# A change to a kernel

A Trainium2 kernel in Tile. Each change is traced through the code before it is run; then its result is given, and at the end why.

## The kernel

This version passes the check below. Parts that the changes do not touch are left out, as marked.

~~~python
import math
from contextlib import ExitStack, contextmanager
import concourse.bass as bass
import concourse.tile as tile
from concourse import mybir
from concourse._compat import with_exitstack
from concourse.bass import ds, ts
from concourse.masks import make_identity
F32 = mybir.dt.float32
F32R = mybir.dt.float32r
AF = mybir.ActivationFunctionType
ALU = mybir.AluOpType
# ... lines 13 to 20 left out
def kernel_body(
# ... lines 22 to 25 left out
    b1: bass.AP,
# ... lines 27 to 31 left out
    ba: bass.AP,
# ... lines 33 to 51 left out
):
    nc = tc.nc
    P = 128
    N, C, S = x.shape
    CR = w1T.shape[1]
    NT = S // P
    IC = 512
    NIC = S // IC
    NP = NT // 2
    H, D = 16, 8
    NPAIR = H // 2
    QB = 2 * IC
    NQB = S // QB
    QT = QB // P
    NF = f1T.shape[1] // P
    TG = 4
    NTG = NT // TG
    SC = IC // N
    const = ctx.enter_context(tc.tile_pool(name="const", bufs=1))
    small = ctx.enter_context(tc.tile_pool(name="small", bufs=2))
    once = ctx.enter_context(tc.tile_pool(name="once", bufs=1))
# ... lines 73 to 85 stand in the diff
        here.clear()
        here.update(before)
    def get(kind, name, dtype=F32):
        pool, shape = here[kind]
        return pool.tile(shape, dtype, tag=kind, name=name)
    def big_tile(name):
        return get("big", name)
    def mid_tile(name):
        return get("mid", name)
    def half_tile(name):
        return get("half", name)
    def pair_psum(name):
        return get("ps_pair", name)
    def one_psum(name):
        return get("ps_one", name)
    BIG, MID, HALF, ONE = (P, S), (P, 2, IC), (P, IC), (P, IC)
    def load(ap, name, shape=None):
        t = const.tile(list(shape or ap.shape), F32, tag=name, name=name)
        nc.gpsimd.dma_start(out=t, in_=ap)
        return t
    def load_row(ap, name):
        return load(ap.partition_broadcast(P), name, (P, ap.shape[-1]))
    def load_twice(ap, name, axis):
        shape = list(ap.shape)
        shape[axis] *= 2
        t = const.tile(shape, F32, tag=name, name=name)
        for i in range(2):
            part = t[:, ts(i, CR)] if axis else t[ts(i, CR), :]
            nc.gpsimd.dma_start(out=part, in_=ap)
        return t
    w1_sb, w2_sb = load_twice(w1T, "w1_sb", 1), load_twice(w2T, "w2_sb", 1)
# ... lines 117 to 123 stand in the diff
    ry_sb = once.tile([P, 1], F32, tag="ry_sb", name="ry_sb")
    nc.gpsimd.memset(f1_sb, 0.0)
    nc.gpsimd.memset(ry_sb, 0.0)
    for f in range(NF):
        nc.gpsimd.dma_start(out=f1_sb[ds(32 * f, D), :], in_=f1T[:, ts(f, P)])
        nc.gpsimd.dma_start(out=ry_sb[ds(32 * f, D), :], in_=ry)
    fb1_sb, f2_sb, fb2_bc = load(fb1, "fb1_sb"), load(f2T, "f2_sb"), load_row(fb2, "fb2_bc")
    g1_bc, be1_bc = load_row(g1, "g1_bc"), load_row(be1, "be1_bc")
    g2_bc, be2_bc = load_row(g2, "g2_bc"), load_row(be2, "be2_bc")
    W_sb, WT_sb, VT_sb = load(W, "W_sb"), load(WT, "WT_sb"), load(VT, "VT_sb")
    gamma_sb, beta_sb = load(gamma, "gamma_sb"), load(beta, "beta_sb")
    nc.vector.tensor_tensor(fb2_bc, fb2_bc, be1_bc, ALU.add)
    ident = const.tile([P, P], F32, tag="ident", name="ident")
    make_identity(nc, ident)
    ones = const.tile([P, P], F32, tag="ones", name="ones")
    nc.vector.memset(ones, 1.0)
    half_pi = const.tile([P, 1], F32, tag="half_pi", name="half_pi")
    nc.vector.memset(half_pi, math.pi / 2)
    minus_half = const.tile([P, NT], F32, tag="minus_half", name="minus_half")
    nc.vector.memset(minus_half, -0.5)
    grp = const.tile([P, P // 4, 4], F32, tag="grp", name="grp")
# ... lines 145 to 156 left out
    V = D + 1
    sel_mirror = const.tile([P, 4, 2, D], F32, tag="sel_mirror", name="sel_mirror")
    nc.vector.memset(sel_mirror, 0.0)
    for i in range(2):
        nc.gpsimd.affine_select(
# ... lines 162 to 166 left out
            pattern=[[-D, 4], [-64, 2], [-1, D]],
            channel_multiplier=1,
        )
    t2_dram = dram.tile([N * P, S], F32, tag="t2", name="t2_dram")
    last_dram = dram.tile([N * P, S], F32, tag="last", name="last_dram")
    x1_dram = [dram.tile([P, S], F32, tag=f"x1_{i}", name=f"x1_dram{i}") for i in range(2)]
    parts_dram = dram.tile([2 * P, S], F32, tag="parts", name="parts_dram")
    ranges = const.tile([1, 2, N * NIC], F32, tag="ranges", name="ranges")
    wx_stats = const.tile([P, N * NIC, 6], F32, tag="wx_stats", name="wx_stats")
    def rsqrt(var, eps, shape, name):
        v = small.tile(shape, F32, tag=f"var{shape[-1]}", name=f"v_{name}")
        nc.vector.tensor_scalar(v, var, eps, None, ALU.add)
# ... lines 179 to 192 stand in the diff
        for k in range(n_tiles):
            nc.vector.bn_stats(st[:, k, :], src[:, k, :])
            nc.vector.bn_aggr(mv[:, k, :], st[:, k, :])
        return mv, rsqrt(mv[:, :, 1], eps, [P, n_tiles], name)
    def normalise(dst, src, mv, rstd, n_tiles):
        for k in range(n_tiles):
# ... lines 199 to 206 stand in the diff
    def blocks(ap):
        return ap.rearrange("p (k e) -> p k e", e=P)
    def row4(bc):
        return bc.unsqueeze(1).broadcast_to([P, TG, P])
    ck = once.tile([P, 1], F32, tag="ck", name="ck")
    cr = once.tile([P, 1], F32, tag="cr", name="cr")
# ... lines 213 to 221 stand in the diff
            nc.vector.bn_stats(st[:, i, :], xs[:, ts(i, IC)])
        mv = once.tile([P, 2], F32, tag="gmv", name=f"gmv{n}")
        nc.vector.bn_aggr(mv, st)
        pg = one_psum(f"pg{n}")
        nc.tensor.matmul(pg[:, 0:1], grp, mv[:, 0:1], start=True, stop=True)
# ... lines 227 to 231 left out
        nc.vector.scalar_tensor_tensor(tv, dm, dm, mv[:, 1:2], ALU.mult, ALU.add)
        pv = one_psum(f"pv{n}")
        nc.tensor.matmul(pv[:, 0:1], grp, tv, start=True, stop=True)
        rstd = rsqrt(pv[:, 0:1], 1e-5, [P, 1], f"g{n}")
        for i in range(NIC):
            nc.vector.tensor_scalar(
# ... lines 238 to 262 stand in the diff
            for ic in range(NIC):
                row_max(n, ic, e1, e2)
        state = {}
        def scores(ic, jp):
            s = pair_psum(f"s{n}_{ic}_{jp}")
            for j in range(2):
                rows = slice(0, CR + 1) if shifted else ts(j, CR)
                nc.tensor.matmul(
                    s[:, j, :],
                    e2[rows, ts(2 * jp + j, P)],
                    e1[rows, ts(ic, IC)],
# ... lines 274 to 276 left out
            p = mid_tile(f"p{n}_{ic}_{jp}")
            nc.scalar.activation(p, s, AF.Exp)
            if jp == 0:
                state["first"] = p
            elif jp == 1:
                total = get("sums", f"total{n}_{ic}")
                nc.vector.tensor_tensor(total, state["first"], p, ALU.add)
                state[ic] = total
            else:
                nc.vector.tensor_tensor(state[ic], state[ic], p, ALU.add)
            return p
        def weigh(ic, jp, p):
            if jp == 0:
                state["acc", ic] = get("ps_acc", f"acc{n}_{ic}")
            for j in range(2):
                nc.tensor.matmul(
                    state["acc", ic],
                    asmT[:, ts(2 * jp + j, P)],
                    p[:, j, :],
# ... lines 296 to 304 stand in the diff
                for k, op in ((0, ALU.min), (1, ALU.max)):
                    at = n * NIC + ic
# ... lines 307 to 315 stand in the diff
                p = scores(ic, jp)
# ... lines 317 to 329 stand in the diff
            for jb in range(4):
                s = pair_psum(f"sm{n}_{ic}_{it}_{jb}")
                for j in range(2):
                    nc.tensor.matmul(
                        s[:, j, :],
                        e1[:CR, ts(TG * ic + it, P)],
                        e2[:CR, ts(2 * jb + j, IC)],
# ... lines 337 to 340 left out
        nm = once.tile([P, TG], F32, tag="nm", name=f"nm{n}_{ic}")
        nc.vector.tensor_reduce(nm, maxima, AX.X, ALU.max, negate=True)
        pm = one_psum(f"pm{n}_{ic}")
        for k in range(TG):
            nc.tensor.matmul(
                pm[CR : CR + 1, ts(k, P)], nm[:, k : k + 1], ident, start=True, stop=True
            )
# ... lines 348 to 358 stand in the diff
        nc.vector.tensor_tensor(
            arg.rearrange("p (a d) -> p a d", d=D),
            x1.rearrange("p (a d) -> p a d", d=D),
# ... lines 362 to 368 stand in the diff
        nc.gpsimd.tensor_tensor(qv[:, :, 0], c[:, :, 1], c[:, :, 2], ALU.mult)
        nc.vector.tensor_tensor(qv[:, :, 1], c[:, :, 0], c[:, :, 1], ALU.mult)
        for d in range(2, D):
# ... lines 372 to 384 stand in the diff
    def attention(n, q):
        qb = blocks(q)
        fixed, _ = here["fixed"]
        misc = get("ps_misc", f"misc{n}")
        turns = []
        q_aug, mirror = [], []
        for i in range(2):
            t = fixed.tile([P, NT * 2 * V + 32 - V], F32, tag=f"q_aug{i}", name=f"q_aug{n}_{i}")
            nc.gpsimd.memset(t, 1.0)
            q_aug.append(t)
            t = fixed.tile([P, QB // 32, 2, 32], F32, tag=f"mirror{i}", name=f"mirror{n}_{i}")
            nc.gpsimd.memset(t, 0.0)
            mirror.append(t)
        def prepare(pair):
# ... lines 399 to 407 stand in the diff
                for h in range(2):
                    for x in range(2):
                        for y in range(2):
                            row = ((2 * pair + h) * 2 + y) * D
                            src = parts_dram[row : row + D, ts(2 * b + x, IC)]
                            nc.sync.dma_start(
                                out=queries[b][ds(64 * h + 32 * x + 16 * y, 16), :],
                                in_=src.unsqueeze(0).broadcast_to([2, D, IC]),
                            )
            load_queries(0)
            for b in range(NQB):
                for h in range(2):
                    row = (2 * pair + h) * 2 * D
                    src = parts_dram[row : row + 2 * D, ts(b, QB)]
                    nc.sync.dma_start(
                        out=keys[b][ts(h, 64), :], in_=src.unsqueeze(0).broadcast_to([4, 2 * D, QB])
                    )
            for b in range(1, NQB):
                load_queries(b)
            later = get("later", f"later{n}_{pair}")
            denom = get("denom", f"denom{n}_{pair}")
            return keys, queries, qa, later, denom
        def mirror_weights(pair, b):
            w = mirror[(pair * (NQB - 1) + b) % 2]
            wv = w.rearrange("p (s t) h m -> p s t h m", s=4)
            own = qb[:, ts(b, QT), ts(pair, 2 * D)].rearrange("p t (h d) -> p t h d", d=D)
            for a in range(4):
                for s in range(4):
                    nc.gpsimd.tensor_copy(wv[ts(a, 32), s, :, :, ts(a, D)], own[ts(s, 32)])
            return w
        pending = []
        def run_pending(turn, count):
            if pending and pending[0][0] <= turn:
                steps = pending[0][1]
                for _ in range(len(steps) if len(steps) <= count + 1 else count):
                    steps.pop(0)()
                if not steps:
                    pending.pop(0)
        def mirror_step(state, s):
            if s == 0:
                state["acc"] = misc[:, ts(len(turns) % 2, P)]
                turns.append(0)
            for h in range(2):
                for x in range(2):
                    nc.tensor.matmul(
                        state["acc"][ts(2 * h + x, 32), :],
                        state["w"][:, QT * (s // 4) + TG * x + s % 4, h, :],
                        state["e"][h][:, :, ds(IC * x + 32 * s, 32)],
# ... lines 456 to 459 left out
            if s == 15:
                dst = state["later"][:, ts(state["batch"], P)]
                if state["b"] == 0:
                    nc.vector.tensor_copy(dst, state["acc"])
                else:
                    nc.vector.tensor_tensor(dst, dst, state["acc"], ALU.add)
        def weigh(it):
            for h in range(2):
                for x in range(2):
                    nc.tensor.matmul(
                        it["acc"][ts(2 * h + x, 32), :],
                        it["qa"][:, ds((2 * it["jt"] + h) * V, 32)],
                        it["e"][h][:, ts(x, IC)],
                        start=it["first"],
                        stop=it["last"],
                        skip_group_check=True,
                    )
        def mirrored_sums(pair, b, denom):
            by_key = small.tile([P, QT, 2], F32, tag="by_key", name=f"by_key{n}_{pair}_{b}")
            total = denom[:, 0, ts(b, QT), :]
            for b0 in range(1, b):
                nc.gpsimd.tensor_tensor(by_key, total, denom[:, b0, ts(b, QT), :], ALU.add)
                total = by_key
            by_token = small.tile([P, QT, 2], F32, tag="by_token", name=f"by_token{n}_{pair}_{b}")
            src = total.rearrange("p (x s) h -> p s x h", s=4)
            dst = by_token.rearrange("p (x a) h -> p a x h", a=4)
# ... lines 486 to 489 left out
        def finish(pair, b, acc, later, sums):
# ... lines 491 to 495 left out
            def rest():
                res = misc[:, ds(2 * P, QT * 2 * V)].rearrange("p (t m) -> p t m", t=QT)
                by_tile = res.rearrange("p (x a) (h e) -> p a h x e", a=4, e=V)
                own = ident.rearrange("p (h x m) -> p h x m", h=2, x=2)[:, :, :, 0:V]
# ... lines 500 to 508 left out
                for x in range(2 if b else 0):
                    nc.tensor.matmul(
                        res[:, ts(x, 4)].rearrange("p a (h e) -> p a h e", e=V)[:, :, :, 0:D],
                        later[:, ts(2 * (b - 1) + x, P)],
# ... lines 513 to 518 left out
                inv = small.tile([P, QT, 2], F32, tag="inv", name=f"inv{n}_{pair}_{b}")
                total = rv[:, :, :, D]
                if b:
                    nc.vector.tensor_tensor(inv, total, sums, ALU.add)
                    total = inv
                nc.vector.reciprocal(inv, total)
                nc.vector.tensor_tensor(
                    qb[:, ts(b, QT), ts(pair, 2 * D)].rearrange("p t (h d) -> p t h d", d=D),
                    rv[:, :, :, 0:D],
                    inv.unsqueeze(3).broadcast_to([P, QT, 2, D]),
                    ALU.mult,
                )
            pending.append((0, [rest]))
        def order(b):
            own, rest = list(range(QT * b, QT * (b + 1))), list(range(QT * (b + 1), NT))
            each = len(rest) // QT
            return [
                jt for k in range(QT) for jt in rest[each * k : each * (k + 1)] + own[k : k + 1]
            ]
        before = None
        turn = 0
        ready = prepare(0)
        for pair in range(NPAIR):
            keys, queries, qa, later, denom = ready
            for b in range(NQB):
                if b < NQB - 1:
                    w = mirror_weights(pair, b)
                sums = mirrored_sums(pair, b, denom) if b else None
                if b == 1 and pair + 1 < NPAIR:
                    ready = prepare(pair + 1)
                acc = get("ps_acc", f"acc{n}_{pair}_{b}")
                batch = None
                tiles = order(b)
                for jt in tiles:
                    name = f"{n}_{pair}_{b}_{jt}"
                    cols = ts(jt % QT, P)
                    ss = [pair_psum(f"s{name}_{h}") for h in range(2)]
                    for h in range(2):
                        for x in range(2):
                            r = ts(2 * h + x, 32)
                            nc.tensor.matmul(
                                ss[h][:, x, :],
                                keys[jt // QT].bitcast(F32R)[r, cols],
# ... lines 562 to 565 left out
                    es = []
                    off = jt >= QT * (b + 1)
                    for h in range(2):
                        e = get("exps", f"e{name}_{h}")
                        nc.scalar.activation(
                            e,
                            ss[h].rearrange("p x c -> p (x c)"),
                            AF.Exp,
                            scale=1.0 / math.sqrt(D),
# ... lines 575 to 580 stand in the diff
                            finish(*before["block"])
# ... lines 582 to 592 stand in the diff
                            "w": w,
                            "e": batch,
                            "b": b,
                            "batch": jt // TG - QT // TG,
                            "later": later,
                        }
                        steps = [lambda st=state, s=s: mirror_step(st, s) for s in range(16)]
                        pending.append((turn + 1, steps))
                    before = {
                        "acc": acc,
                        "qa": qa,
                        "jt": jt,
                        "e": es,
                        "first": jt == tiles[0],
                        "last": jt == tiles[-1],
                        "block": (pair, b, acc, later, sums),
                    }
        weigh(before)
        finish(*before["block"])
        while pending:
            run_pending(turn + 2, 16)
    def feed_forward(n, i, xs, q, x1_rows, t2_rows, last):
        tiles, cols = ts(i, TG), ts(i, IC)
        x1 = get("x1", f"x1_{n}_{i}")
        nc.sync.dma_start(out=x1, in_=x1_rows[:, cols])
        nc.gpsimd.tensor_tensor(blocks(x1), blocks(x1), row4(bc_bc), ALU.add)
        pt = transposed(blocks(q[:, cols]), f"pc{n}_{i}")
        cT = get("fhalf", f"cT{n}_{i}")
        nc.scalar.copy(cT, pt)
        yield
        pa = one_psum(f"pw{n}_{i}")
        for k in range(TG):
# ... lines 625 to 665 stand in the diff
                nc.tensor.matmul(
                    po[:, ts(k, P)],
                    hs[f // 2][:, f % 2, ts(k, P)],
                    f2_sb[:, f, :],
# ... lines 670 to 695 stand in the diff
        nc.vector.bn_stats(wx_stats[:, n * NIC + i, :], pw)
    shift = const.tile([P, 1], F32, tag="shift", name="shift")
    WsT = const.tile([P, P], F32, tag="WsT", name="WsT")
    def fold_norm():
        bmv = once.tile([P, 2], F32, tag="bmv", name="bmv")
        nc.vector.bn_aggr(bmv, wx_stats)
        scale = once.tile([P, 1], F32, tag="scale", name="scale")
        nc.vector.tensor_tensor(scale, rsqrt(bmv[:, 1:2], 1e-5, [P, 1], "bn"), gamma_sb, ALU.mult)
        nc.vector.tensor_tensor(shift, bmv[:, 0:1], scale, ALU.mult)
        nc.vector.tensor_tensor(shift, beta_sb, shift, ALU.subtract)
        Ws = half_tile("Ws")[:, 0:P]
        nc.vector.tensor_scalar(Ws, W_sb, scale, None, ALU.mult)
        pw = one_psum("pws")
        nc.tensor.transpose(pw[:, 0:P], Ws, ident)
# ... lines 710 to 723 stand in the diff
            cols = ts(i, IC)
            dst = held["every"][:, n, cols] if final else get("fhalf", f"last{n}_{i}")
# ... lines 726 to 733 stand in the diff
        ]
    def step(queue):
        while queue:
            if next(queue[0], queue) is not queue:
                return
# ... lines 739 to 763 stand in the diff
                im["q"],
                n == "r",
                lambda ic: own.append(tokens(n, ic, im["xs"], im["q"], im["x1"])),
                meanwhile,
            )
            while own or late:
                step(own)
# ... lines 771 to 804 stand in the diff
                        active.remove(g)
    held = {}
    ends = ctx.enter_context(ExitStack())
    def hold_every():
        pool = ends.enter_context(tc.tile_pool(name="every", bufs=1))
        held["every"] = pool.tile([P, N, S], F32, tag="every", name="every")
        for n in range(N - 1):
            for i in range(2):
                cols = ts(i, S // 2)
                nc.sync.dma_start(out=held["every"][:, n, cols], in_=last_dram[ts(n, P), cols])
    x_rows = x.rearrange("n c s -> (n c) s")
    t2_rows = [t2_dram[ts(n, P), :] for n in range(N)]
    before = None
    for n in range(N):
        image = open_image(n, ts(n, P), "right" if n % 2 else "left")
        first_stage(image, before)
        if before:
            before["close"]()
        second_stage(image)
# ... lines 824 to 846 stand in the diff
            wx = one_psum(f"wx{t + WARM}")[:, 0 : N * C].rearrange("p (n c) -> p n c", n=N)
            nc.tensor.matmul(
                wx[:, :, c0:],
                WsT,
                by_run[:, :, 0 : C - c0, t % L],
                start=True,
                stop=y is None,
                skip_group_check=True,
            )
            if y is not None:
# ... lines 857 to 863 stand in the diff
        nc.vector.tensor_tensor(ok, ok, ok, ALU.mult)
        nc.vector.tensor_scalar(ok, ok, TOL * TOL, None, ALU.is_le)
        nc.vector.tensor_reduce(least, ok, AX.XY, ALU.min)
        pl = one_psum("pleast")
        nc.tensor.transpose(pl[0:1, 0:P], least, ident)
        nc.vector.tensor_reduce(bad[:, 0:1], pl[0:1, 0:P], AX.X, ALU.min)
        nc.vector.tensor_scalar(ranges[:, 0, :], ranges[:, 0, :], LEAST, None, ALU.is_ge)
        nc.vector.tensor_scalar(ranges[:, 1, :], ranges[:, 1, :], MOST, None, ALU.is_le)
        nc.vector.tensor_reduce(bad[:, 1:2], ranges, AX.XY, ALU.min)
# ... lines 873 to 894 stand in the diff
    with tc.If(any_bad > 0):
        with tc.For_i(0, N * P, P) as r0:
            image = open_image("r", ds(r0, P), "left")
            first_stage(image, None)
            second_stage(image)
            third_stage(image, False)
            image["close"]()
        with stage(
            "again", big=((P, N, S), 1), mid=(MID, 2), half=(HALF, 2), ps_pair=(MID, 2), ps_one=(ONE, 2)
        ):
            every = big_tile("every_again")
            for n in range(N):
                nc.sync.dma_start(out=every[:, n, :], in_=last_dram[ts(n, P), :])
                for i in range(NIC):
                    token_products(n, i, every[:, n, ts(i, IC)])
            fold_norm()
            with tc.For_i(0, S, SC) as s0:
                t2s = mid_tile("t2s")[:, 0, :].rearrange("p (n t) -> p n t", n=N)
                for n in range(N):
                    nc.sync.dma_start(out=t2s[:, n, :], in_=t2_rows[n][:, ds(s0, SC)])
                wx = pair_psum("wxs")[:, 0, :].rearrange("p (t n) -> p t n", n=N)
                for n in range(N):
                    nc.tensor.matmul(
                        wx[:, :, n],
                        WsT,
                        every[:, n, ds(s0, SC)],
# ... lines 921 to 924 left out
                ys = half_tile("ys").rearrange("p (t n) -> p t n", n=N)
                y = state
                for t in range(SC):
# ... lines 928 to 931 left out
                    nc.scalar.activation(y, wx[:, t, :], AF.Sigmoid, bias=shift)
                nc.vector.tensor_copy(state, y)
                nc.vector.tensor_tensor(t2s, t2s, ys.rearrange("p t n -> p n t"), ALU.add)
                for n in range(N):
                    nc.sync.dma_start(out=out[n][:, ds(s0, SC)], in_=t2s[:, n, :])
def kernel(**inputs):
# ... lines 938 to 940 left out
    from concourse import mybir as _mybir
    from concourse.bass_utils import run_bass_kernel_spmd as _run
    a = {k: _np.asarray(v) for k, v in inputs.items()}
    n, c, h, w = a["x"].shape
    conv, attn, ffn = "L0_conv_", "L1_attn_", "L1_ffn_"
# ... lines 946 to 949 left out
    laid = [
        ("x", a["x"].reshape(n, c, h * w)),
        ("w1T", a[conv + "w1"].T),
        ("b1", column(conv + "b1")),
        ("a1", row(conv + "a1")),
        ("w2T", a[conv + "w2"].T),
        ("b2", column(conv + "b2")),
        ("a2", row(conv + "a2")),
        ("waT", a[conv + "wa"].T),
        ("ba", row(conv + "ba")),
        ("aa", row(conv + "aa")),
        ("rx", row(attn + "rx_theta")),
        ("ry", column(attn + "ry_theta")),
        ("w_combT", a[attn + "w_comb"].T),
# ... lines 964 to 980 left out
    for name, v in laid:
        v = _np.ascontiguousarray(v)
        arrays[f"in_{name}_dram"] = v
        args.append(
            nc.dram_tensor(
# ... lines 986 to 988 left out
    args.append(nc.dram_tensor("out_0_dram", (n, c, h * w), F32, kind="ExternalOutput").ap())
# ... lines 990 to 993 left out
~~~

## The check

Each version is built for the chip and then run in the instruction-level simulator with its race detector on. The run must end, and the outputs must be finite and agree with the reference within bounds. A version can fail by a data race, a semaphore race, a deadlock, NaN or inf, wrong values, a read of memory that it has not written, or a refusal by the build. The simulator fills memory that was never written with NaN and refuses most reads of bytes that still belong to an earlier tile. Tile gives a tile its slot at its first write; tiles of one tag take their slots in the order in which the code first writes them, while other ready work may be reordered; a deadlock over slots is found when the kernel is built.

## Change 1, to the kernel above

~~~diff
--- before.py
+++ after.py
@@ -73,13 +73,19 @@
     dram = ctx.enter_context(tc.tile_pool(name="dram", bufs=1, space=DRAM))
     here = {}
     @contextmanager
-    def stage(name, **pools):
+    def stage(name, sides={}, **pools):
         before = dict(here)
         with ExitStack() as stack:
             for kind, (shape, bufs) in pools.items():
                 space = PSUM if kind.startswith("ps_") else bass.MemoryType.SB
                 pool = stack.enter_context(
-                    tc.tile_pool(name=f"{name}_{kind}", bufs=bufs, space=space)
+                    tc.tile_pool(
+                        name=f"{name}_{kind}",
+                        bufs=bufs,
+                        space=space,
+                        side=sides.get(kind),
+                        reuse_waits="tile",
+                    )
                 )
                 here[kind] = (pool, list(shape))
             yield
@@ -117,7 +123,14 @@
     b1_sb, b2_sb = load_twice(b1, "b1_sb", 0), load_twice(b2, "b2_sb", 0)
     wa_sb = load(waT, "wa_sb")
     a1_sb, a2_sb, aa_sb = load_row(a1, "a1_sb"), load_row(a2, "a2_sb"), load_row(aa, "aa_sb")
-    ba_bc = load_row(ba, "ba_bc")
+    ba_row = load(ba, "ba_row")
+    for t in (a1_sb, a2_sb, aa_sb):
+        nc.vector.tensor_scalar(t, t, -1.0, None, ALU.mult)
+    minus_b = []
+    for i, b in enumerate((b1_sb, b2_sb)):
+        t = const.tile([P, 1], F32, tag=f"minus_b{i}", name=f"minus_b{i}")
+        nc.vector.tensor_scalar(t, b, -1.0, None, ALU.mult)
+        minus_b.append(t)
     rx_bc = load_row(rx, "rx_bc")
     wc_sb, bc_bc = load(w_combT, "wc_sb"), load_row(b_comb, "bc_bc")
     f1_sb = const.tile([P, P], F32, tag="f1_sb", name="f1_sb")
@@ -179,14 +192,19 @@
         r = small.tile(shape, F32, tag=f"rstd{shape[-1]}", name=f"r_{name}")
         nc.gpsimd.tensor_tensor(r, v, minus_half[: shape[0], : shape[1]], ALU.pow)
         return r
-    def cos_into(dst, arg, k, r):
+    def cos_steps(dst, arg, k, r):
         nc.vector.tensor_scalar(k, arg, 1.0 / (2 * math.pi), ROUND, ALU.mult, ALU.add)
         nc.vector.tensor_scalar(k, k, ROUND, None, ALU.subtract)
         nc.vector.scalar_tensor_tensor(r, k, -TWO_PI_1, arg, ALU.mult, ALU.add)
+        yield
         nc.vector.scalar_tensor_tensor(r, k, -TWO_PI_2, r, ALU.mult, ALU.add)
         nc.vector.scalar_tensor_tensor(r, k, -TWO_PI_3, r, ALU.mult, ALU.add)
+        yield
         nc.vector.scalar_tensor_tensor(r, r, -1.0, r, ALU.mult, ALU.max)
         nc.scalar.activation(dst, r, AF.Sin, bias=half_pi[: dst.shape[0]], scale=-1.0)
+    def cos_into(dst, arg, k, r):
+        for _ in cos_steps(dst, arg, k, r):
+            pass
     def token_stats(src, n_tiles, eps, name):
         st = small.tile([P, n_tiles, 6], F32, tag=f"st{n_tiles}", name=f"st_{name}")
         mv = small.tile([P, n_tiles, 2], F32, tag=f"mv{n_tiles}", name=f"mv_{name}")
@@ -199,8 +217,8 @@
             nc.vector.tensor_scalar(
                 dst[:, k, :], src[:, k, :], mv[:, k, 0:1], rstd[:, k : k + 1], ALU.subtract, ALU.mult
             )
-    def transposed(src, name):
-        pt = one_psum(name)
+    def transposed(src, name, kind="ps_one"):
+        pt = get(kind, name)
         for k in range(TG):
             nc.tensor.transpose(pt[:, ts(k, P)], src[:, k, :], ident)
         return pt
@@ -213,9 +231,11 @@
     cry = once.tile([P, 1], F32, tag="cry", name="cry")
     cos_into(cry, ry_sb, ck, cr)
     nc.vector.tensor_scalar(f1_sb, f1_sb, cry, None, ALU.mult)
-    def prelu(dst, y, z, slope):
-        nc.vector.tensor_scalar(z, y, 0.0, slope, ALU.min, ALU.mult)
-        nc.vector.scalar_tensor_tensor(dst, y, 0.0, z, ALU.max, ALU.add)
+    def prelu(dst, src, plus, minus, bias, minus_slope):
+        b0, b1 = bias
+        nc.scalar.activation(plus, src, AF.Relu, bias=b0)
+        nc.scalar.activation(minus, src, AF.Relu, bias=b1, scale=-1.0)
+        nc.vector.scalar_tensor_tensor(dst, minus, minus_slope, plus, ALU.mult, ALU.add)
     def layer0(n, xs, xh, shifted, done, meanwhile):
         st = once.tile([P, NIC, 6], F32, tag="gst", name=f"gst{n}")
         for i in range(NIC):
@@ -238,25 +258,28 @@
                 xh[:, ts(i, IC)], xs[:, ts(i, IC)], gm, rstd, ALU.subtract, ALU.mult
             )
         e1, e2 = big_tile(f"e1_{n}"), big_tile(f"e2_{n}")
-        for e, w, b, a, name in ((e1, w1_sb, b1_sb, a1_sb, "a"), (e2, w2_sb, b2_sb, a2_sb, "b")):
+        for e, w, b, a, name in (
+            (e1, w1_sb, (b1_sb, minus_b[0]), a1_sb, "a"),
+            (e2, w2_sb, (b2_sb, minus_b[1]), a2_sb, "b"),
+        ):
             for i in range(NIC // 2):
                 pc = pair_psum(f"pc{name}{n}_{i}")
                 for j in range(2):
                     nc.tensor.matmul(pc[:, j, :], w, xh[:, ts(2 * i + j, IC)], start=True, stop=True)
                 y, z = mid_tile(f"y{name}{n}_{i}"), mid_tile(f"z{name}{n}_{i}")
-                nc.scalar.activation(y, pc, AF.Identity, bias=b)
-                prelu(e[:, ts(i, 2 * IC)].rearrange("p (a b) -> p a b", a=2), y, z, a)
+                prelu(e[:, ts(i, 2 * IC)].rearrange("p (a b) -> p a b", a=2), pc, y, z, b, a)
                 meanwhile()
         asmT = big_tile(f"asmT{n}")
         for i in range(NIC):
             pc = one_psum(f"pa{n}_{i}")
             for k in range(TG):
+                out_k = pc[:, ts(k, P)]
+                nc.tensor.matmul(out_k, ones[0:1, :], ba_row, start=True, stop=False)
                 nc.tensor.matmul(
-                    pc[:, ts(k, P)], xh[:, ts(TG * i + k, P)], wa_sb, start=True, stop=True
+                    out_k, xh[:, ts(TG * i + k, P)], wa_sb, start=False, stop=True
                 )
             y, z = half_tile(f"ya{n}_{i}"), half_tile(f"za{n}_{i}")
-            nc.vector.tensor_tensor(blocks(y), blocks(pc), row4(ba_bc), ALU.add)
-            prelu(asmT[:, ts(i, IC)], y, z, aa_sb)
+            prelu(asmT[:, ts(i, IC)], pc, y, z, (0.0, 0.0), aa_sb)
             meanwhile()
         if shifted:
             nc.vector.memset(e2[CR : CR + 1, :], 1.0)
@@ -296,9 +319,13 @@
                     start=jp == 0 and j == 0,
                     stop=jp == NP - 1 and j == 1,
                 )
+        def take(ic):
+            acc = state.pop(("acc", ic))
+            state["sum", ic] = half_tile(f"taken{n}_{ic}")
+            nc.scalar.copy(state["sum", ic], acc)
         def result(ic):
-            total, acc = state.pop(ic), state.pop(("acc", ic))
-            sm = pair_psum(f"sum{n}_{ic}")[:, 0, :]
+            total, taken = state.pop(ic), state.pop(("sum", ic))
+            sm = get("ps_tok", f"sum{n}_{ic}")
             for j in range(2):
                 nc.tensor.matmul(sm, ones, total[:, j, :], start=j == 0, stop=j == 1)
             if not shifted:
@@ -307,9 +334,9 @@
                     nc.vector.tensor_reduce(ranges[:, k, at : at + 1], sm[0:1, :], AX.X, op)
             inv = half_tile(f"inv{n}_{ic}")
             nc.vector.reciprocal(inv, sm)
-            o = half_tile(f"o{n}_{ic}")
-            nc.vector.tensor_tensor(o, acc, inv, ALU.mult)
-            nc.gpsimd.tensor_tensor(xs[:, ts(ic, IC)], xs[:, ts(ic, IC)], o, ALU.add)
+            nc.vector.tensor_tensor(taken, taken, inv, ALU.mult)
+            nc.gpsimd.tensor_tensor(xs[:, ts(ic, IC)], xs[:, ts(ic, IC)], taken, ALU.add)
+            done(ic)
         before = None
         for ic in range(NIC):
             for jp in range(NP):
@@ -317,13 +344,14 @@
                 if before is not None:
                     weigh(*before)
                     if before[1] == NP - 1:
-                        result(before[0])
-                        done(before[0])
+                        take(before[0])
+                    elif before[0] and before[1] == 0:
+                        result(before[0] - 1)
                 before = (ic, jp, p)
                 meanwhile()
         weigh(*before)
+        take(NIC - 1)
         result(NIC - 1)
-        done(NIC - 1)
     def row_max(n, ic, e1, e2):
         maxima = once.tile([P, TG, 4], F32, tag="mx", name=f"mx{n}_{ic}")
         for it in range(TG):
@@ -348,11 +376,15 @@
         nc.vector.tensor_copy(e1[CR : CR + 1, ts(ic, IC)], pm[CR : CR + 1, :])
     def tokens(n, i, xs, q, x1_rows):
         cols = ts(i, IC)
-        pt = transposed(blocks(xs[:, cols]), f"pt{n}_{i}")
+        yield
+        yield
+        yield
+        pt = transposed(blocks(xs[:, cols]), f"pt{n}_{i}", "ps_tok")
         x1 = get("thalf", f"x1_{n}_{i}")
         nc.scalar.copy(x1, pt)
         yield
         mv, rstd = token_stats(blocks(x1), TG, 1e-5, f"t{n}_{i}")
+        yield
         normalise(blocks(x1), blocks(x1), mv, rstd, TG)
         nc.sync.dma_start(out=x1_rows[:, cols], in_=x1)
         arg, k, r = (get("thalf", f"{name}{n}_{i}") for name in ("arg", "k", "r"))
@@ -362,7 +394,8 @@
             rx_bc.unsqueeze(1).broadcast_to([P, IC // D, D]),
             ALU.add,
         )
-        cos_into(r, arg, k, r)
+        yield
+        yield from cos_steps(r, arg, k, r)
         yield
         c = r.rearrange("p (a d) -> p a d", d=D)
         qv = q[:, cols].rearrange("p (a d) -> p a d", d=D)
@@ -372,13 +405,17 @@
             nc.vector.tensor_tensor(qv[:, :, d], qv[:, :, d - 1], c[:, :, d], ALU.mult)
             if d > 2:
                 nc.gpsimd.tensor_tensor(qv[:, :, 0], qv[:, :, 0], c[:, :, d], ALU.mult)
+            if d == 4:
+                yield
+        yield
         yield
         rows = parts_dram.rearrange("(h y d) s -> y h d s", y=2, d=D)
-        pt = transposed(blocks(q[:, cols]), f"pq{n}_{i}")
+        pt = transposed(blocks(q[:, cols]), f"pq{n}_{i}", "ps_tok")
         high, low = get("thalf", f"high{n}_{i}"), get("thalf", f"low{n}_{i}")
         pv = pt.rearrange("p (a s c) -> p a s c", a=4, s=4)
         hv, lv = (t.rearrange("p (s a c) -> p a s c", a=4, s=4) for t in (high, low))
         nc.scalar.copy(hv.bitcast(F32R), pv)
+        yield
         nc.vector.tensor_tensor(lv, pv, hv, ALU.subtract)
         for y, part in enumerate((high, low)):
             nc.sync.dma_start(out=rows[y][:, :, cols], in_=part)
@@ -399,9 +436,13 @@
             own = qb[:, :, ts(pair, 2 * D)].rearrange("p (k a) (h d) -> p a k h d", a=4, d=D)
             qa = q_aug[pair % 2]
             qv = qa[:, 0 : NT * 2 * V].rearrange("p (k s h e) -> p s k h e", s=4, h=2, e=V)
-            for a in range(4):
-                for s in range(4):
-                    nc.gpsimd.tensor_copy(qv[ts(a, 32), s, :, :, 0:D], own[ts(s, 32), a])
+            parts = ((0, 6), (6, 8)) if pair == 0 else ((0, 8),)
+            for k0, k1 in parts:
+                for a in range(4):
+                    for s in range(4):
+                        nc.gpsimd.tensor_copy(
+                            qv[ts(a, 32), s, k0:k1, :, 0:D], own[ts(s, 32), a, k0:k1]
+                        )
             keys = [get("keys", f"keys{n}_{pair}_{b}") for b in range(NQB)]
             queries = [get("queries", f"queries{n}_{pair}_{b}") for b in range(NQB)]
             def load_queries(b):
@@ -575,6 +616,8 @@
                             accum_out=denom[:, b, jt, h : h + 1] if off else None,
                         )
                         es.append(e)
+                    run_pending(turn, 3 if b < 2 else 2)
+                    turn += 1
                     if before is not None:
                         weigh(before)
                         if before["last"]:
@@ -582,11 +625,8 @@
                     if off:
                         if jt % TG == 0:
                             batch = [get("flipped", f"t{name}_{h}") for h in range(2)]
-                        nc.vector.transpose(batch[0][:, jt % TG, :], es[0])
-                    run_pending(turn, 4 if b == 0 else 3)
-                    turn += 1
-                    if off:
-                        nc.vector.transpose(batch[1][:, jt % TG, :], es[1])
+                        for h in range(2):
+                            nc.vector.transpose(batch[h][:, jt % TG, :], es[h])
                     if off and jt % TG == TG - 1:
                         state = {
                             "name": name,
@@ -625,41 +665,42 @@
             nc.tensor.matmul(pa[:, ts(k, P)], cT[:, ts(k, P)], wc_sb, start=True, stop=True)
         v = get("fhalf", f"v{n}_{i}")
         nc.vector.tensor_tensor(v, pa, x1, ALU.add)
+        yield
         mv, rstd = token_stats(blocks(v), TG, 1e-5, f"v{n}_{i}")
+        yield
         normalise(blocks(v), blocks(v), mv, rstd, TG)
         nc.vector.tensor_tensor(blocks(v), blocks(v), row4(g1_bc), ALU.mult)
         nc.gpsimd.tensor_tensor(blocks(x1), blocks(v), row4(fb2_bc), ALU.add)
+        yield
         z, zk, zr = (
             small.tile([P, TG, D], F32, tag=name, name=f"{name}{n}_{i}") for name in ("z", "zk", "zr")
         )
         be1_z = be1_bc[:, 0:D].unsqueeze(1).broadcast_to([P, TG, D])
         nc.vector.tensor_tensor(z, blocks(v)[:, :, 0:D], be1_z, ALU.add)
         cos_into(zr, z, zk, zr)
+        yield
+        yield
         zs = get("fhalf", f"zs{n}_{i}")
         nc.vector.tensor_copy(
             zs.rearrange("p (k r d) -> p k r d", k=TG, d=D),
             zr.unsqueeze(2).broadcast_to([P, TG, P // D, D]),
         )
         yield
-        yield
         pz = transposed(blocks(zs), f"pz{n}_{i}")
         zT = get("fhalf", f"zT{n}_{i}")
         nc.vector.tensor_copy(zT, pz)
         yield
         hs = []
-        phs = [pair_psum(f"ph{n}_{i}_{fp}") for fp in range(NF // 2)]
-        for f in range(NF):
-            rows = ds(32 * f, D)
-            nc.tensor.matmul(
-                phs[f // 2][:, f % 2, :], f1_sb[rows, :], zT[rows, :], start=True, stop=True
-            )
-        for f in range(NF):
-            if f % 2 == 0:
-                hs.append(get("hT", f"hT{n}_{i}_{f}"))
-            nc.scalar.activation(
-                hs[-1][:, f % 2, :], phs[f // 2][:, f % 2, :], AF.Relu, bias=fb1_sb[:, f : f + 1]
-            )
-        yield
+        for f0 in range(0, NF, 2):
+            phs = [one_psum(f"ph{n}_{i}_{f}") for f in range(f0, f0 + 2)]
+            hs.append(get("hT", f"hT{n}_{i}_{f0}"))
+            for j in range(2):
+                rows = ds(32 * (f0 + j), D)
+                nc.tensor.matmul(phs[j], f1_sb[rows, :], zT[rows, :], start=True, stop=True)
+            for j in range(2):
+                bias = fb1_sb[:, f0 + j : f0 + j + 1]
+                nc.scalar.activation(hs[-1][:, j, :], phs[j], AF.Relu, bias=bias)
+            yield
         po = one_psum(f"pf{n}_{i}")
         for k in range(TG):
             for f in range(NF):
@@ -670,26 +711,33 @@
                     start=f == 0,
                     stop=f == NF - 1,
                 )
+            if k == 1:
+                yield
+        px = transposed(blocks(xs[:, cols]), f"px{n}_{i}")
+        yield
         u = get("fhalf", f"u{n}_{i}")
         nc.vector.tensor_tensor(u, po, x1, ALU.add)
         mv, rstd = token_stats(blocks(u), TG, 1e-5, f"u{n}_{i}")
+        yield
         normalise(blocks(u), blocks(u), mv, rstd, TG)
         nc.vector.tensor_tensor(blocks(u), blocks(u), row4(g2_bc), ALU.mult)
         nc.gpsimd.tensor_tensor(blocks(u), blocks(u), row4(be2_bc), ALU.add)
         yield
-        pt = transposed(blocks(xs[:, cols]), f"px{n}_{i}")
         t2 = get("fhalf", f"t2_{n}_{i}")
-        nc.vector.tensor_tensor(t2, u, pt, ALU.add)
+        nc.vector.tensor_tensor(t2, u, px, ALU.add)
         mv, rstd = token_stats(blocks(t2), TG, 1e-5, f"w{n}_{i}")
+        yield
         normalise(blocks(u), blocks(t2), mv, rstd, TG)
-        yield
         pt = transposed(blocks(t2), f"pt2_{n}_{i}")
         t2T = get("fhalf", f"t2T{n}_{i}")
         nc.scalar.copy(t2T, pt)
         nc.sync.dma_start(out=t2_rows[:, cols], in_=t2T)
         yield
         pt = transposed(blocks(u), f"pl{n}_{i}")
-        last(n, i, pt)
+        tokens_i = last(n, i, pt)
+        yield
+        if n != "r":
+            token_products(n, i, tokens_i)
     def token_products(n, i, tokens):
         pw = one_psum(f"pwx{n}_{i}")
         nc.tensor.matmul(pw, WT_sb, tokens, start=True, stop=True)
@@ -710,14 +758,14 @@
         nc.vector.tensor_copy(WsT, pw[:, 0:P])
     def open_image(n, rows, side):
         stack = ExitStack()
-        pool = stack.enter_context(tc.tile_pool(name=f"image{n}", bufs=1, side=side))
+        pool = stack.enter_context(tc.tile_pool(name=f"image{n}", bufs=1, side=side, reuse_waits="tile"))
         xs = pool.tile([P, S], F32, tag="xs", name=f"xs{n}")
         q = pool.tile([P, S], F32, tag="q", name=f"q{n}")
         for i in range(4):
             eng = nc.sync if i % 2 == 0 else nc.scalar
             eng.dma_start(out=xs[:, ts(i, S // 4)], in_=x_rows[rows, ts(i, S // 4)])
         at = n % 2 if isinstance(n, int) else 0
-        return {"n": n, "xs": xs, "q": q, "x1": x1_dram[at], "rows": rows, "close": stack.close}
+        return {"n": n, "xs": xs, "q": q, "x1": x1_dram[at], "rows": rows, "side": side, "close": stack.close}
     def feed_forwards(im, final=False):
         n, rows = im["n"], im["rows"]
         def last(n, i, pt):
@@ -726,8 +774,7 @@
             nc.scalar.copy(dst, pt)
             if not final:
                 nc.sync.dma_start(out=last_dram[rows, cols], in_=dst)
-            if n != "r":
-                token_products(n, i, dst)
+            return dst
         return [
             feed_forward(n, i, im["xs"], im["q"], im["x1"], t2_dram[rows, :], last)
             for i in range(NTG)
@@ -739,25 +786,29 @@
             queue.pop(0)
     def first_stage(im, before):
         n = im["n"]
-        with stage(
-            f"conv{n}",
+        pools = dict(
             big=(BIG, 3),
             mid=(MID, 5),
-            sums=(MID, 1),
+            sums=(MID, 2),
             half=(HALF, 4),
-            thalf=(HALF, 5),
             x1=(HALF, 2),
             fhalf=(HALF, 5),
             hT=(MID, 2),
+            thalf=(HALF, 5),
+            ps_acc=(ONE, 1),
             ps_pair=(MID, 2),
-            ps_acc=(ONE, 2),
             ps_one=(ONE, 2),
-        ):
+            ps_tok=(ONE, 1),
+        )
+        if im["side"] == "right":
+            pools = {"thalf": pools.pop("thalf"), **pools}
+        engines = {nc.tensor.engine, nc.scalar.engine, nc.vector.engine}
+        with stage(f"conv{n}", **pools), tc.manual_schedule(engines=engines):
             late = feed_forwards(before) if before else []
-            own, turns = [], []
+            own = []
             def meanwhile():
-                step(late if len(turns) % 2 else own)
-                turns.append(0)
+                step(own)
+                step(late)
             layer0(
                 n,
                 im["xs"],
@@ -771,34 +822,36 @@
                 step(late)
     def second_stage(im):
         n = im["n"]
-        with stage(
-            f"attn{n}",
+        pools = dict(
             fixed=((P,), 1),
             keys=((P, QB), 6),
             queries=((P, IC), 6),
             exps=((P, QB), 6),
+            denom=((P, NQB - 1, NT, 2), 2),
+            later=((P, (NT - QT) * 32), 2),
+            half=(HALF, 2),
             flipped=((P, TG, QB), 4),
-            later=((P, (NT - QT) * 32), 2),
-            denom=((P, NQB - 1, NT, 2), 2),
-            half=(HALF, 2),
+            ps_acc=(ONE, 1),
             ps_pair=(MID, 3),
-            ps_acc=(ONE, 1),
             ps_misc=(ONE, 1),
-        ):
+        )
+        sides = {"flipped": "right"}
+        if im["side"] == "right":
+            pools, sides = {"flipped": pools.pop("flipped"), **pools}, {}
+        with stage(f"attn{n}", sides, **pools):
             with tc.manual_schedule(engines={nc.tensor.engine, nc.scalar.engine, nc.vector.engine}):
                 attention(n, im["q"])
     def third_stage(im, final):
         with stage(
             f"ffn{im['n']}",
-            x1=(HALF, 4),
-            fhalf=(HALF, 16),
+            x1=(HALF, 5),
+            fhalf=(HALF, 18),
             hT=(MID, 6),
-            ps_pair=(MID, 2),
-            ps_one=(ONE, 4),
+            ps_one=(ONE, 8),
         ):
             waiting, active = feed_forwards(im, final), []
             while waiting or active:
-                if waiting and len(active) < 3:
+                if waiting and len(active) < 4:
                     active.append(waiting.pop(0))
                 for g in list(active):
                     if next(g, active) is active:
@@ -824,23 +877,27 @@
         before = image
     hold_every()
     third_stage(before, True)
+    before["close"]()
     with stage("fold", half=(HALF, 1), ps_one=(ONE, 1)):
         fold_norm()
     C, L, WARM, TOL = 64, S // 64, 16, 1e-6
     LEAST, MOST = 1e-25, 1e25
-    TQ = L // 4
     every = held["every"]
     by_run = every.rearrange("p n (c t) -> p n c t", t=L)
     least = const.tile([P, 1], F32, tag="least", name="least")
     bad = const.tile([1, 4], F32, tag="bad", name="bad")
     bad_int = const.tile([1, 1], mybir.dt.int32, tag="bad_int", name="bad_int")
-    with stage("runs", big=(BIG, 4), mid=(MID, 4), half=(HALF, 4), ps_one=(ONE, 2)):
+    with stage("runs", t2=((P, 2 * IC), 4 * N), half=(HALF, 4), ps_one=(ONE, 2)):
         warm = []
         for i in range(2):
             w = half_tile(f"warm{i}")[:, 0 : N * C].rearrange("p (n c) -> p n c", n=N)
             nc.gpsimd.memset(w, 0.0)
             warm.append(w)
-        hist = [big_tile(f"hist{k}").rearrange("p (t n c) -> p t n c", t=TQ, n=N) for k in range(4)]
+        t2s = []
+        for n in range(N):
+            for i in range(4):
+                t2s.append((n, i, get("t2", f"t2s{n}_{i}")))
+                nc.sync.dma_start(out=t2s[-1][2], in_=t2_rows[n][:, ts(i, 2 * IC)])
         y = None
         for t in range(-WARM, L):
             c0 = 1 if t < 0 else 0
@@ -857,7 +914,7 @@
                 nc.tensor.matmul(
                     wx[:, :, c0:], VT_sb, y[:, :, c0:], start=False, stop=True, skip_group_check=True
                 )
-            y = warm[t % 2] if t < 0 else hist[t // TQ][:, t % TQ]
+            y = warm[t % 2] if t < 0 else by_run[:, :, :, t]
             nc.scalar.activation(y[:, :, c0:], wx[:, :, c0:], AF.Sigmoid, bias=shift)
         ok = half_tile("ok")[:, 0 : N * (C - 1)].rearrange("p (n c) -> p n c", n=N)
         nc.vector.tensor_tensor(ok, y[:, :, 0 : C - 1], warm[1][:, :, 1:], ALU.subtract)
@@ -873,22 +930,12 @@
         nc.vector.tensor_tensor(bad[:, 2:3], bad[:, 0:1], bad[:, 1:2], ALU.mult)
         nc.vector.tensor_scalar(bad[:, 3:4], bad[:, 2:3], -1.0, 1.0, ALU.mult, ALU.add)
         nc.vector.tensor_copy(bad_int, bad[:, 3:4])
-        CP = 2 * IC // L
-        for n in range(N):
-            for i in range(S // (2 * IC)):
-                t2c = mid_tile(f"t2c{n}_{i}").rearrange("p a b -> p (a b)")
-                nc.sync.dma_start(out=t2c, in_=t2_rows[n][:, ts(i, 2 * IC)])
-                tc_view = t2c.rearrange("p (c t) -> p t c", t=L)
-                for k in range(4):
-                    nc.vector.tensor_tensor(
-                        tc_view[:, ts(k, TQ), :],
-                        tc_view[:, ts(k, TQ), :],
-                        hist[k][:, :, n, ts(i, CP)],
-                        ALU.add,
-                    )
-                nc.sync.dma_start(out=out[n][:, ts(i, 2 * IC)], in_=t2c)
+        for n, i, t2 in t2s:
+            cols = ts(i, 2 * IC)
+            nc.vector.tensor_tensor(t2, t2, every[:, n, cols], ALU.add)
+            eng = nc.sync if i % 2 == 0 else nc.scalar
+            eng.dma_start(out=out[n][:, cols], in_=t2)
     ends.close()
-    before["close"]()
     state = const.tile([P, N], F32, tag="state", name="state")
     nc.gpsimd.memset(state, 0.0)
     any_bad = nc.values_load(bad_int[0:1, 0:1], min_val=0, max_val=1)
~~~

### Trace

1. Hunks, in order.
- `stage` gains `sides` and `reuse_waits="tile"`.
- `ba_bc` becomes `ba_row`; the slopes are negated; `minus_b` is new.
- `cos_into` is split into the generator `cos_steps`; `transposed` gains `kind`.
- `prelu` becomes two Relu activations and one vector operation. The bias of `asmT` becomes a K=1 matmul.
- `take`/`result` are split; `sm` moves to tag `ps_tok`; `done` moves inside `result`.
- `tokens` gains yields and uses `ps_tok`.
- `attention`: `parts`, the place of `run_pending`, the transposes.
- `feed_forward`: new yields, `phs` in `ps_one`, `px` transposed early, `token_products` after a yield.
- Image pools and stage pools are reordered. The conv stage gets `ps_acc` 1, `ps_tok` 1, and `tc.manual_schedule` over the tensor, scalar and vector engines.
- The third stage uses `ps_one` 8 and four active generators.
- The final recurrence writes into `by_run`; `t2` is preloaded; the image closes earlier.

2. Constants. `row_max` covers the keys in `range(4)` times two blocks of 512, so S = 4096, NIC = 8, NP = 16, NTG = 8, TG = 4. The old `hist` held 4·S = S·N floats per partition, so N = 4.

3. PSUM totals. Conv: 1 + 2·2 + 2 + 1 = 8 banks. Attention: 1 + 3·2 + 1 = 8. Third stage: 8. Each fills the eight banks of 2 KiB and no more.

4. `prelu`. `plus` = relu(y+b) and `minus` = relu(−y−b); `minus_slope` is −a, so dst = relu(y+b) − a·relu(−(y+b)), the same function. `minus_b` is written from `b1_sb`/`b2_sb` before use. Scalar and vector may both access PSUM. The slope tiles are negated after their loads and read nowhere else in the printed lines.

5. `ba_row`. The `start=True` bias matmul and the `start=False` matmul on the same 128 columns follow each other, so the four groups in the bank do not interleave. The next group's clear of the bank's bits comes only after the previous group has finished adding. The shape returned by `row` is in left-out lines; nothing is guessed about it.

6. `ps_acc` with one slot. `weigh(ic,0)` first writes `acc` after `take(ic-1)` has issued `nc.scalar.copy(state["sum", ic], acc)`, so the release comes earlier in program order. `sums` has two slots: `total(ic)` is first written in `scores(ic,1)`, before `result(ic-1)` reads `total(ic-1)`. Two are live, which fits.

7. `ps_tok` with one slot. In `tokens`, `pq` stays live across the yield between `nc.scalar.copy(hv...)` and the subtract into `lv`. Can `sm` come between? `result(ic)` runs in iteration (ic+1, jp=1), and the first `step(own)` follows in that iteration. Resume numbers: 1 to 3 idle, 4 `pt` and x1, 5 stats, 6 arg, 7 to 9 cosine, 10 and 11 products, 12 idle, 13 `pq`, 14 `lv` and the end. Those are jp = 13 and 14; the next `result` is at jp = 1 of the next ic. `sm` never falls between.

8. `ps_one` with two slots in the conv stage. It serves `pa{n}_{i}` of `asmT` and every PSUM tile of `feed_forward`. Which tiles are live across yields? Resumes of one `feed_forward`:
- 1 `pc`, `cT`; 2 `pw`, `v`; 3 stats; 4 normalise; 5 cosine; 6 empty; 7 `zs`; 8 `pz`, `zT`.
- 9 and 10 `phs` (NF = 4, two pairs); 11 `po` for k = 0, 1, ending at `if k == 1: yield`.
- 12 `po` for k = 2, 3, then `px = transposed(...)`, then `yield`.
- 13 `nc.vector.tensor_tensor(u, po, x1, ALU.add)`; 14 normalise; 15 `t2` reads `px`.

After resume 12 and before 13, both `po` and `px` are unread: two live `ps_one` tiles out of two slots.

9. Where is `layer0` then? For n = 1, `late` holds eight generators and `own` is empty. Each `meanwhile` resumes `late[0]` once. The e1 and e2 loops call it 4 + 4 = 8 times. The `asmT` loop calls it once per i, at the end. So `pc` of iteration i is first written after 8 + i resumes.
- i = 0: after 8, `pz` has been copied; both slots free.
- i = 3: after 11, `po` holds one slot; `pc` takes the other and the two Relu activations release it.
- i = 4: after 12, `po` and `px` hold both. `pc` has no slot.

10. Does anything release one? The first reader of `po` is the vector add into `u`, in resume 13, which `meanwhile()` issues at the end of iteration i = 4. Before it on the vector engine stands iteration 4's `scalar_tensor_tensor(dst, minus, ...)`. That waits for the Relu activations, which wait for the `pc` matmuls, which wait for the slot of `po`. The add into `u` comes behind the `scalar_tensor_tensor`.

Could the scheduler hoist the add? The new `tc.manual_schedule(engines=engines)` names tensor, scalar and vector; read as keeping code order on them, it forbids that. Previously the conv stage had no such line, and `phs` used `ps_pair`, so other ready work could pass. The cycle is closed: PE waits for vector, vector for scalar, scalar for PE.

11. Does the count depend on NF? With NF = 2, resumes 10 to 12 move one earlier and the clash falls at i = 3. It happens either way.

12. Remaining places. `fhalf` with five slots: eight tiles per generator, and each sixth finds the first released, since generators run one at a time. `thalf`: `low` takes the slot of x1, last read by the arg add and the DMA. In the runs stage, `by_run[..., t]` is read by the `WsT` matmul before the Sigmoid writes it, and columns 48 to 63 are read in the warm-up before t = 48. The image closes on the right side while `every` has no side argument; its default side is not printed.

13. Weighing. The slot cycle at `pa1_4` is fixed by counts, so it is met on every schedule that keeps code order, while the kernel is built. The doubts are the unprinted shape of `ba` and the exact meaning of `manual_schedule`; neither shows an earlier fault. The forecast is a deadlock over the two `ps_one` slots.

Verdict before the run: it deadlocks (chance of passing: 13 in 100).

### Result

The version deadlocked.

~~~text
DeadlockException: Deadlock detected!
Tile x1_0_2_20783 (needed by I-20784, InstDMACopy from kernel.py::657) is waiting for a slot of tag 'x1' of pool 'conv1_x1' (bufs=2); all of that tag's slots are held by x1_0_0_20143, x1_0_1_20481.
Tile pa1_4_20349 (needed by I-20350, InstMatmult from kernel.py::277) is waiting for a slot of tag 'ps_one' of pool 'conv1_ps_one' (bufs=2); all of that tag's slots are held by pf0_0_20313, px0_0_20344.
If the tiles on a line above must be live at the same time, raise bufs= for their tag or give some of them another tag.
  line 1037, in kernel: with _tile.TileContext(nc) as tc:
~~~

## Trying a fix

Steps 8 to 10 found it: `pf0_0` and `px0_0` are `po` and `px`, holding both `ps_one` slots while `pa1_4` waits. `x1_0_2` is a blocked prefetch. Writing `px` after the add into `u` leaves one slot for `pc`.

~~~diff
--- before.py
+++ after.py
@@ -714,8 +714,8 @@
             if k == 1:
                 yield
-        px = transposed(blocks(xs[:, cols]), f"px{n}_{i}")
         yield
         u = get("fhalf", f"u{n}_{i}")
         nc.vector.tensor_tensor(u, po, x1, ALU.add)
+        px = transposed(blocks(xs[:, cols]), f"px{n}_{i}")
         mv, rstd = token_stats(blocks(u), TG, 1e-5, f"u{n}_{i}")
         yield
~~~

After each resume at most one `ps_one` tile of `feed_forward` stays unread: `po` after 11 and 12, `px` after 13 and 14. Each `pc` of `asmT` therefore finds the other slot. Pool sizes and the number of resumes are unchanged. The first `attn0` build must already have passed its slots. The remaining doubt is a numerical or race fault in the stages after `conv1`, which the deadlock kept from running. Chance of passing: 83 in 100.

The patched version passed the check.

The run confirms that the slot cycle is gone and that nothing else fails the check; it was not run on a chip. The patch cures the fault: in code order the add that frees `po` now stands before the first write of `px`, and no `pc` is written between `po` and that add with `px` unread as well. Given up is one resume of lead; `px` still comes two resumes before `t2`. The forecast's "in the stages after `conv1`" is too narrow: the build stopped, so no stage had run in the simulator.

## Why change 1 failed

The deciding rule is in the text of the check: a tile gets its slot at its first write, and a deadlock over slots is found when the kernel is built.

In the earlier passing kernel no `ps_one` tile stayed unread over a yield of `feed_forward`, and the conv stage had no `tc.manual_schedule`.

On a chip. The build stops while the instructions are being ordered, so no program exists and nothing reaches a chip.

The trace in hindsight. The forecast was right, by the right cause. Steps 8 to 10 decided it, and they hold: the message names the same tile and holders, and the patched version, which changes only when `px` is written, passed.

Recounted: 15 resumes to `t2`, 14 for `tokens`, eight PSUM banks in each of the three stages of step 3, S = 4096, N = 4. Step 1 slips, without effect on the forecast: the image pool is not reordered, it gains `reuse_waits="tile"`.

NF = 4 in step 8 was not derived; the clash at `pa1_4` fits it, against `i = 3` for NF = 2. The reading of `manual_schedule` in step 10 was an assumption, and the results agree. The shape of `ba` rested on left-out lines; the patched version keeps those matmuls and passes, so it is sound for the check. Step 12 did not examine tag `x1`.

To carry over. When a yield comes to lie between a tile's first write and its last use, and engines are put in code order, count the tiles of that tag that still have a use ahead at each resume. Compare them with `bufs`, including the tiles that the interleaved code draws from the same tag.
